# A change to a kernel

A Trainium2 kernel in raw Bass. Each change is traced through the code before it is run; then its result is given, and at the end why.

## The inputs

From the reference program:

~~~python
kernel_name = 'mk_flamingo_gated_d2_seqx_r8_fbb3c4'
~~~

The reference program's inputs, by name, type and shape:

~~~text
x: float32 [16, 128, 256]
ctx_2048: float32 [16, 128, 256]
g_xattn: float32 [2]
g_ffn: float32 [2]
L0_ffn_W_syn: float32 [1024, 256]
L0_ffn_b_syn: float32 [1024]
L0_ffn_W_out: float32 [256, 1024]
L0_ffn_b_out: float32 [256]
L0_ffn_gamma: float32 [256]
L0_ffn_beta: float32 [256]
L1_xattn_ssm_kernel: float32 [16, 256]
L1_xattn_D: float32 [16]
L1_ffn_gate_w: float32 [64, 256]
L1_ffn_w_gate_up: float32 [64, 352, 256]
L1_ffn_w_down: float32 [64, 256, 176]
L1_ffn_ws_gate_up: float32 [704, 256]
L1_ffn_ws_down: float32 [256, 352]
~~~

## The kernel

This version passes the check below. Parts that the changes do not touch are left out, as marked.

~~~python
import concourse.bass as bass
from concourse import mybir
from contextlib import ExitStack
def build(nc, x, ctxn, ctxT, ctxH, toep, gates_in, wsynT, woutT, bsyn, bout, gamma, beta, ssm_D,
          gateT, wexp, wd1, wsgu, wsd, out):
    f32, bf16, i32, u32 = mybir.dt.float32, mybir.dt.bfloat16, mybir.dt.int32, mybir.dt.uint32
    ALU = mybir.AluOpType
    ACT = mybir.ActivationFunctionType
    AX = mybir.AxisListType
    P = 128
    NT = 16
    D = 256
    N = 1024
# ... lines 14 to 20 left out
    SIG = 13.3
    DENS = N * 0.1755
# ... lines 23 to 39 left out
    with ExitStack() as ctx:
        def sb(name, shape, dt=f32):
            return ctx.enter_context(nc.sbuf_tensor(name, shape, dt))
        def sem(name):
            return ctx.enter_context(nc.semaphore(name))
        X = sb("X", [P, NT, D])
        Z = sb("Z", [P, NT * N])
        z = Z[:, :].rearrange("p (t n) -> p t n", n=N)
        wraw = Z[:, 0:4 * N].rearrange("p (a n) -> p a n", a=4)
        prods = Z[:, 8448:8448 + 4096].rearrange("p (a n) -> p a n", a=2)
        kv = Z[:, 12544:12544 + 4 * NT * NPR].rearrange("p (a m b r) -> p a m b r", a=2, m=2, b=NT)
        H2 = sb("H2", [P, NT, D])
        OT = H2[:, :, :].rearrange("p b (c d) -> p (b c) d", c=2).rearrange("p (l b) d -> p l b d", l=2)
        qT = sb("qT", [P, 2, NT, P])
        wt = sb("wt", [P, 4, N])
        wsyn = wt[:, 0:2, :]
# ... lines 56 to 58 left out
        attn = hidT[:, 0, :].rearrange("p (a e d) -> p a e d", a=2, e=2)
        qn = hidT[:, 1, 0:512].rearrange("p (a d) -> p a d", a=2)
        vTs = hidT[:, 1, 512:1024].rearrange("p (a e s) -> p a e s", a=2, e=2)
# ... lines 62 to 66 left out
        hs = sb("hs", [P, 2, D])
        hTs = sb("hTs", [P, 2, 2, P])
        bsyn_b = sb("bsyn_b", [P, N])
        bout_b = sb("bout_b", [P, D])
        gam_b = sb("gam_b", [P, D])
        bet_b = sb("bet_b", [P, D])
        D_b = sb("D_b", [P, NH])
        ident = sb("ident", [P, P])
        onesf = sb("onesf", [P, P])
        neghalf = sb("neghalf", [P, NT])
# ... lines 77 to 87 stand in the diff
        rsum = sb("rsum", [P, 2])
        wabs = sb("wabs", [P, 2])
        wsc = sb("wsc", [P, 2])
        wcut = sb("wcut", [P, 2])
        wneg = sb("wneg", [P, 2])
        spread = sb("spread", [P, 2])
# ... lines 94 to 173 left out
        psum = ctx.enter_context(nc.psum_tensor("psum", [P, 8, 512], f32))
        banks = [psum[:, i, :] for i in range(8)]
        pT, pA, pC, pY = banks[0:2], banks[2:4], banks[4:6], banks[6:8]
        r_turn, r_log = banks[0], banks[1]
# ... lines 178 to 184 stand in the diff
        w_ready = sem("w_ready")
        wabs_ready = sem("wabs_ready")
        wsum_done = sem("wsum_done")
# ... lines 188 to 193 stand in the diff
        attn_ready = sem("attn_ready")
        v_scaled = sem("v_scaled")
        pv_done = sem("pv_done")
        x1_done = sem("x1_done")
        hs_ready = sem("hs_ready")
        hT_full = sem("hT_full")
        hT_ready = sem("hT_ready")
        z_done = sem("z_done")
        z_ready = sem("z_ready")
        h2b_done = sem("h2b_done")
# ... lines 204 to 207 left out
        bad_ready = sem("bad_ready")
        bad_done = sem("bad_done")
        hid_ready = sem("hid_ready")
# ... lines 211 to 218 stand in the diff
        tdiag_ready = sem("tdiag_ready")
        kv_ready = sem("kv_ready")
        conv_done = sem("conv_done")
# ... lines 222 to 226 left out
        x3_done = sem("x3_done")
        out_done = sem("out_done")
        v_step = sem("v_step")
# ... lines 230 to 286 left out
        ctx_in = [sem("ctx_in0"), sem("ctx_in1")]
        head_in = [sem("head_in0"), sem("head_in1")]
# ... lines 289 to 301 stand in the diff
            def load_ctx(b, par):
                sp.dma_start(ctx_s[:, par, :], ctxn[b]).then_inc(ctx_in[par], 16)
                sp.dma_start(ctxT_s[:, par], ctxT[b].rearrange("(k p) s -> p k s", p=P)).then_inc(ctx_in[par], 16)
            load_ctx(0, 0)
            load_ctx(1, 1)
            with sp.Fori(1, NT // 2) as i:
                for par in range(2):
                    b = 2 * i + par
                    sp.wait_ge(sc_done, b - 1)
                    sp.wait_ge(v_scaled, b - 1)
                    alone(sp, "sp")
# ... lines 313 to 330 left out
            def load_weights(e, s, done):
                sp.dma_start(w_sb[:, s, :], wexp[e]).then_inc(done, 16)
                sp.dma_start(wd1_sb[:, s, :], wd1[e]).then_inc(done, 16)
# ... lines 334 to 352 left out
            with sp.Fori(0, n) as b:
# ... lines 354 to 357 left out
                sp.dma_start(xs_sb[:, 0, 0, :], xs_rows[bass.ds(row, P), :]).then_inc(o_x, 16)
# ... lines 359 to 361 left out
            for q in range(2):
                for j in range(2):
                    if (q, j) == (0, 0):
                        sp.wait_ge(o_add, 16 * n)
                        alone(sp, "sp")
# ... lines 367 to 372 left out
            for c in range(4):
                sp.wait_ge(sum_done, c + 1)
                sp.dma_start(out[4 * c:4 * c + 4].rearrange("t p d -> p t d"), X[:, 4 * c:4 * c + 4, :]).then_inc(out_done, 16)
            sp.wait_ge(out_done, 64)
        @block.gpsimd
# ... lines 378 to 383 stand in the diff
                               base=0, pattern=[[-1, P]], channel_multiplier=1)
            pool.iota(iota9[:, :], pattern=[[1, 9]], base=0, channel_multiplier=0,
                      allow_small_or_imprecise_dtypes=True).then_inc(consts, 1)
            def pow_half(n):
                pool.wait_ge(var_ready, n)
                pool.tensor_tensor(rstd[:, :], mv[:, :, 1], neghalf[:, :], ALU.pow).then_inc(rstd_ready, 1)
# ... lines 390 to 402 left out
            pow_half(1)
            for a_ in acc:
                for c in range(T // P // 8):
                    pool.dma_start(a_[8 * c * P:8 * (c + 1) * P, :].rearrange("(p r) d -> p r d", r=8),
                                   fill[:, 0:1, 0:D].to_broadcast([P, 8, D])).then_inc(zeroed, 16)
                pool.dma_start(a_[T:T + P, :], fill[:, 0, 0:D]).then_inc(zeroed, 16)
            pool.wait_ge(zeroed, 16 * 12)
            pool.iota(fill[:, :, CT:CT + 1], pattern=[[0, 2], [0, 1]], base=T, channel_multiplier=1,
                      allow_small_or_imprecise_dtypes=True).then_inc(c_done, 1)
            pool.wait_ge(c_done, 1)
# ... lines 413 to 425 stand in the diff
                    pool.wait_ge(conv_done, h - 1)
                at = 0
                for d in range(HD):
                    m = pool.tensor_tensor(kv[:, par, :, :, at:at + HD - d], ctxH_s[:, par, :, :, 0:HD - d],
                                           ctxH_s[:, par, :, :, d:HD], ALU.mult)
                    at += HD - d
# ... lines 432 to 435 left out
            with pool.Fori(1, NH // 2) as i:
                products(2 * i, 0, i, False)
# ... lines 438 to 444 stand in the diff
                    u = 2 * i + par
                    pool.wait_ge(slots_ready, u + 1)
                    for q in range(2):
                        for k in range(K):
                            pool.indirect_dma_start(
                                out=xs_rows[:, :],
                                out_offset=bass.IndirectOffsetOnAxis(ap=slot[:, 2 * u + q, k:k + 1], axis=0),
# ... lines 452 to 455 left out
            with pool.Fori(0, n) as b:
# ... lines 457 to 460 left out
            def add_rows(i, s, first):
                e, turn = 4 * i + s, 2 * i + s // 2
                pool.wait_ge(y_ready, e + 1)
                alone(pool, "pool")
                for j in range(2):
                    if not (first and s < 2):
                        pool.wait_ge(added[s % 2][j], 16 * turn)
# ... lines 468 to 477 left out
            with pool.Fori(0, n) as b:
                pool.wait_ge(o_yr, b + 2)
                alone(pool, "pool")
                pool.indirect_dma_start(
                    out=acc[0][:, :], out_offset=bass.IndirectOffsetOnAxis(ap=toki[:, 0, 0:1], axis=0),
                    in_=y_sb[:, 0, 0, :], in_offset=None, compute_op=ALU.add).then_inc(o_add, 16)
                pool.wait_ge(o_add, 16 * b + 16)
                alone(pool, "pool")
# ... lines 486 to 598 stand in the diff
                pe.wait_ge(tdiag_ready, h + 1)
                if not first:
                    pe.wait_ge(o3_ready, 2 * h - 2)
                for g in range(2):
                    r = [kv[:, par, m_, 8 * g:8 * g + 8, :].rearrange("p b r -> p (b r)") for m_ in range(2)]
                    w = 8 * NPR
                    pe.matmul(psum[:, 4 * par + g, 0:w], tdiag[:, par, :], r[0], start=True, stop=True)
                    pe.matmul(psum[:, 4 * par + 2 + g, 0:w], toep_s[:, par, 1, :], r[0], start=True, stop=False)
                    m = pe.matmul(psum[:, 4 * par + 2 + g, 0:w], tdiag[:, par, :], r[1], start=False, stop=True)
# ... lines 608 to 626 left out
            for b in range(NT):
                if b >= 4:
                    pe.wait_ge(x3_done, b - 3)
# ... lines 630 to 632 left out
            pe.wait_ge(x3_done, NT)
# ... lines 634 to 736 left out
            with pe.Fori(0, n) as b:
# ... lines 738 to 752 left out
                pe.matmul(pY[0][:, 0:D], hid0[:, 0, 0:P], wd0_sb[:, 0, :], start=True, stop=False)
                pe.matmul(pY[0][:, 0:D], hid1[:, 0, 0:P], wd1_sb[:, 0, :], start=False, stop=True).then_inc(o_y, 1)
        @block.scalar
        def _(act):
            for dst, src, n in ((gates, gates_in, 4), (bsyn_b, bsyn, N), (bout_b, bout, D), (gam_b, gamma, D),
                                (bet_b, beta, D), (D_b, ssm_D, NH)):
# ... lines 759 to 787 stand in the diff
                with act.Fori(NTD, NT) as t:
                    m = act.activation(ajunk[:, t - NTD, :], z[:, t, :], ACT.Sign, bias=nthr[:, bass.ds(t, 1)],
# ... lines 790 to 816 stand in the diff
                    act.activation(OT[:, l, :, bass.ds(h * HD, HD)],
                                       psum[:, 4 * par + l, OS:OS + P].rearrange("p (b j) -> p b j", j=HD), ACT.Copy).then_inc(o3_ready, 1)
            with act.Fori(0, NH // 2) as i:
                keep_sums(2 * i, 0)
                keep_sums(2 * i + 1, 1)
            with act.Fori(0, NPAIR // 2) as i:
                for par in range(2):
                    u = 2 * i + par
                    act.wait_ge(rT_full, u + 1)
                    act.activation(xT[:, par], r_turn[:, :].rearrange("p (k c) -> p k c", k=2), ACT.Copy).then_inc(rT_ready, 1)
# ... lines 827 to 835 left out
            def evac(e, par, first):
# ... lines 837 to 839 left out
                act.activation(xT[:, par], pT[par][:, :].rearrange("p (k c) -> p k c", k=2), ACT.Copy).then_inc(xT_ready, 1)
# ... lines 841 to 862 left out
            with act.Fori(0, n) as b:
                act.wait_ge(o_T, b + 1)
                act.activation(xT[:, 0, :, 0:P], pT[0][:, 0:CAP].rearrange("p (k c) -> p k c", k=2), ACT.Copy).then_inc(o_Tr, 1)
# ... lines 866 to 869 left out
        def _(dve):
            v = {"at": 0, "k": 0}
            def link(ins):
                v["k"] += 1
                ins.then_inc(v_step, 1)
                dve.wait_ge(v_step, v["at"] + v["k"])
            def loop_in(i0, per):
                v["save"] = v["at"] + v["k"]
                return v["save"]
            def tiles(lo_, hi_, per, body):
                start = v["at"] + v["k"]
                with dve.Fori(lo_, hi_) as i:
                    v["at"], v["k"] = start + (i - lo_) * per, 0
# ... lines 883 to 995 stand in the diff
            dve.tensor_scalar(nthr[:, :], thr[:, :], -1.0, None, ALU.mult).then_inc(thr_ready, 1)
            def count(t, at):
                return dve.tensor_scalar(junk[:, t, :], z[:, t, :], at[:, bass.ds(t, 1)], 0.0, ALU.is_ge, ALU.add,
                                         accum_out=cnt[:, bass.ds(t, 1)])
            for r in range(ROUNDS):
                with dve.Fori(0, NTD) as t:
# ... lines 1002 to 1004 left out
                link(dve.tensor_scalar(cnt[:, NTD:NT], cnt[:, NTD:NT], 0.5, N / 2.0, ALU.mult, ALU.add))
                dve.tensor_scalar(up[:, :], cnt[:, :], float(TOPK), None, ALU.is_gt)
# ... lines 1007 to 1034 left out
            with dve.Fori(NTD, NT) as t:
                dve.tensor_scalar(junk[:, t - NTD, :], z[:, t, :], hi[:, bass.ds(t, 1)], 0.0, ALU.is_ge, ALU.add,
                                  accum_out=chi[:, bass.ds(t, 1)]).then_inc(l_step, 1)
            dve.wait_ge(l_step, NTD * ROUNDS + NT - NTD)
            def keep_max(i):
                for par in range(2):
                    t = 2 * i + par
                    dve.scalar_tensor_tensor(hidden[:, par, :], z[:, t, :], hi[:, bass.ds(t, 1)], z[:, t, :],
                                             ALU.is_lt, ALU.mult).then_inc(masked, 1)
# ... lines 1044 to 1063 left out
            with dve.If(n_bad > 0):
                with dve.Fori(0, NT) as t:
# ... lines 1066 to 1069 left out
                    for q in range((TOPK - 1) // 8):
# ... lines 1071 to 1074 left out
                        alone(dve, "dve")
# ... lines 1076 to 1078 left out
                    alone(dve, "dve")
                    dve.max(m8[:, 0, :], hidden[:, 0, :]).then_inc(p_step, 1)
                    k += 1
                    assert k == steps
                    dve.wait_ge(p_step, 2 + t * steps + k)
                    dve.tensor_copy(thr[:, bass.ds(t, 1)], m8[:, 0, (TOPK - 1) % 8:(TOPK - 1) % 8 + 1])
# ... lines 1085 to 1135 stand in the diff
                    dve.wait_ge(conv_done, h - 1)
                dve.scalar_tensor_tensor(tdiag[:, par, :], ident[:, :], D_b[:, bass.ds(h, 1)], toep_s[:, par, 0, :], ALU.mult, ALU.add).then_inc(tdiag_ready, 1)
            def times_q(h, par):
                dve.wait_ge(conv_done, h + 1)
                R = prods[:, par, :].rearrange("p (g b j s) -> p g b j s", g=4, b=8, j=HD)
                Y = psum[:, 4 * par:4 * par + 4, 0:8 * NPR].rearrange("p g (b r) -> p g b r", r=NPR)
                at = 0
                for d in range(HD):
                    n = HD - d
                    y = Y[:, :, :, at:at + n]
                    q0 = qT[:, :, :, bass.ds(h * HD, n)].rearrange("p l (g b) i -> p (l g) b i", g=2)
# ... lines 1147 to 1155 left out
            dve.wait_ge(qT_ready, NT)
# ... lines 1157 to 1159 left out
            with dve.Fori(1, NH // 2) as i:
                diag(2 * i, 0, i, False)
                times_q(2 * i - 1, 1)
                diag(2 * i + 1, 1, i, False)
                times_q(2 * i, 0)
            times_q(NH - 1, 1)
# ... lines 1166 to 1175 stand in the diff
                for q in range(2):
                    dve.tensor_scalar(hst[:, par, q, :], X[:, 2 * u + q, :], mv[:, 2 * u + q, 0:1], rstd[:, bass.ds(2 * u + q, 1)], ALU.subtract, ALU.mult)
                    m = dve.tensor_scalar(H[:, 2 * u + q, 0:D], X[:, 2 * u + q, :], mv[:, 2 * u + q, 0:1], rstd[:, bass.ds(2 * u + q, 1)], ALU.subtract, ALU.mult)
                m.then_inc(h_ready, 1)
            def route(u, par):
                dve.wait_ge(logits_done, u + 1)
                link(dve.tensor_copy(lg[:, :, :], r_log[:, 0:2 * E].rearrange("p (q e) -> p q e", q=2)))
                alone(dve, "dve")
# ... lines 1184 to 1195 left out
                dve.tensor_reduce(mask[:, :, :], oh[:, :, :, :].rearrange("p q k e -> p q e k"), AX.X, ALU.max).then_inc(mask_ready, 1)
# ... lines 1197 to 1266 left out
            with dve.Fori(0, n) as b:
                dve.tensor_copy(gcol[:, :], gidx[:, bass.ds(b, 1)]).then_inc(gcol_ready, 1)
                dve.wait_ge(padded, 16 * b + 16)
                alone(dve, "dve")
            def weights(i, s, first):
                e, par, turn = 4 * i + s, s % 2, 2 * i + s // 2
                dve.wait_ge(xs_in[s], 16 * i + 16)
                if not first:
                    dve.wait_ge(added[par][0], 16 * turn - 16)
                    dve.wait_ge(added[par][1], 16 * turn - 16)
# ... lines 1277 to 1313 left out
            with dve.Fori(0, n) as b:
                dve.tensor_copy(ovcol[:, 0:1], rows_f[:, 2, bass.ds(b, 1)]).then_inc(o_col, 1)
# ... lines 1316 to 1326 left out
                dve.tensor_scalar(y_sb[:, 0, 0, :], pY[0][:, 0:D], wtok[:, 0, 0:1], None, ALU.mult).then_inc(o_yr, 1)
# ... lines 1328 to 1383 left out
~~~

## The check

Each version is built for the chip and then run in the instruction-level simulator with its race detector on. The run must end, and the outputs must be finite and agree with the reference within bounds. A version can fail by a data race, a semaphore race, a deadlock, NaN or inf, wrong values, a read of memory that it has not written, or a refusal by the build. The simulator fills memory that was never written with NaN and refuses most reads of bytes that still belong to an earlier tile. The race detector takes semaphore waits and drains, with what follows from them, as order. Queue order serves between TensorE's matmuls and transposes, except in the row-tile case below; on another engine it does not order a compute instruction's write after an earlier compute instruction's read, whatever the distance. It also counts as data races, when nothing orders them, two engines on one PSUM bank and 32-partition quadrant, reads included; two matmuls from different row tiles of one tiling mode into one bank and quadrant; and two Pool instructions in which different Q7 cores both read or both write the same 16 partitions, the cores being counted from each operand's start partition. A wait on an engine's compute instruction covers its earlier compute instructions. Most reads of SBUF or PSUM bytes last written under another tensor's name are refused, padding included.

## Change 1, to the kernel above

~~~diff
--- before.py
+++ after.py
@@ -77,11 +77,11 @@
         iota9 = sb("iota9", [P, 9])
         gates = sb("gates", [P, 4])
         tg = sb("tg", [P, 4])
-        stats = sb("stats", [P, 6])
+        stats = sb("stats", [P, NT, 6])
+        eps2 = sb("eps2", [P, 2])
         mv = sb("mv", [P, NT, 2])
-        mvt = sb("mvt", [P, 2])
+        mvt = sb("mvt", [P, NT, 2])
         rstd = sb("rstd", [P, NT])
-        nmr = sb("nmr", [P, NT])
         smax = sb("smax", [P, 2])
         nsmax = sb("nsmax", [P, 2, 2])
         asum = sb("asum", [P, 2, 2])
@@ -178,7 +178,7 @@
         s_up, s_y = banks[2:5], banks[5:7]
         junk = qT[:, :, :, :].rearrange("p l b i -> p (l b i)").bitcast(bf16).rearrange("p (t n) -> p t n", n=N)
         ajunk = hh[:, :, :].rearrange("p a n -> p (a n)").bitcast(bf16).rearrange("p (t n) -> p t n", n=N)
-        x_in = sem("x_in")
+        x_in = [sem(f"x_in{c}") for c in range(4)]
         small_in = sem("small_in")
         wraw_in = sem("wraw_in")
         consts = sem("consts")
@@ -188,6 +188,9 @@
         tg_ready = sem("tg_ready")
         var_ready = sem("var_ready")
         rstd_ready = sem("rstd_ready")
+        var2_ready, rstd2_ready = sem("var2_ready"), sem("rstd2_ready")
+        var3_ready, rstd3_ready = sem("var3_ready"), sem("rstd3_ready")
+        var4_ready, rstd4_ready = sem("var4_ready"), sem("rstd4_ready")
         qn_ready = sem("qn_ready")
         sc_done = sem("sc_done")
         smax_ready = sem("smax_ready")
@@ -211,8 +214,6 @@
         hidT_full = sem("hidT_full")
         hidT_ready = sem("hidT_ready")
         o_done = sem("o_done")
-        y0_done = sem("y0_done")
-        yn_ready = sem("yn_ready")
         qs_ready = sem("qs_ready")
         qT_full = sem("qT_full")
         qT_ready = sem("qT_ready")
@@ -289,13 +290,26 @@
         tick = {n: sem("tick_" + n) for n in ("pool", "dve", "sp", "pe", "act")}
         def alone(eng, name):
             eng.sem_inc(tick[name], 1)
+        def there(t):
+            return type(t) is not int or 0 <= t < NT
+        def later(t):
+            return type(t) is not int or t >= 2
+        EARLY, LATE = 6, NT - 2
+        def pipeline(eng, first, last, body):
+            for b in range(first, EARLY):
+                body(b, b % 2)
+            with eng.Fori(EARLY // 2, LATE // 2) as i:
+                body(2 * i, 0)
+                body(2 * i + 1, 1)
+            for b in range(LATE, last + 1):
+                body(b, b % 2)
         block = ctx.enter_context(nc.Block())
         def bc(ap, n):
             return ap.rearrange("(a n) -> a n", a=1).to_broadcast([P, n])
         @block.sync
         def _(sp):
             for c in range(4):
-                sp.dma_start(X[:, 4 * c:4 * c + 4, :], x[4 * c:4 * c + 4].rearrange("b p d -> p b d")).then_inc(x_in, 16)
+                sp.dma_start(X[:, 4 * c:4 * c + 4, :], x[4 * c:4 * c + 4].rearrange("b p d -> p b d")).then_inc(x_in[c], 16)
             sp.dma_start(wraw[:, 0:2, :], wsynT.rearrange("(k p) n -> p k n", p=P)).then_inc(wraw_in, 16)
             sp.dma_start(wraw[:, 2:4, :].rearrange("p a n -> p (a n)").rearrange("p (c d) -> p c d", c=8),
                          woutT.rearrange("(c p) d -> p c d", p=P)).then_inc(wraw_in, 16)
@@ -378,6 +392,8 @@
         def _(pool):
             pool.memset(ident[:, :], 0.0)
             pool.memset(onesf[:, :], 1.0)
+            pool.memset(eps2[:, 0:1], 0.0)
+            pool.memset(eps2[:, 1:2], 1e-5)
             pool.memset(neghalf[:, :], -0.5).then_inc(p_step, 1)
             pool.wait_ge(p_step, 1)
             pool.affine_select(out=ident[:, :], in_=ident[:, :], compare_op=ALU.not_equal, fill=1.0,
@@ -413,13 +429,24 @@
             with pool.Fori(0, E) as i:
                 pool.dma_start(rows_v[i, 0:CAP, :].rearrange("(p b) d -> p (b d)", b=2),
                                fill[:, :, :].rearrange("p b d -> p (b d)")).then_inc(filled, 16)
-            pow_half(2)
-            with pool.Fori(0, NT) as b:
-                pool.wait_ge(hs_ready, b + 1)
-                pool.tensor_tensor(H2[:, b, :], H2[:, b, :], bout_b[:, :], ALU.add)
-                pool.tensor_tensor(X[:, b, :], X[:, b, :], bet_b[:, :], ALU.add).then_inc(h2b_done, 1)
-            pow_half(3)
-            pow_half(4)
+            def pow_tile(t, ready, done):
+                pool.wait_ge(ready, t + 1)
+                alone(pool, "pool")
+                pool.tensor_tensor(rstd[:, bass.ds(t, 1)], mv[:, t, 1:2], neghalf[:, 0:1], ALU.pow).then_inc(done, 1)
+            def first_blocks(b, par):
+                if there(b - 1):
+                    pow_tile(b - 1, var2_ready, rstd2_ready)
+                if there(b - 2):
+                    pool.wait_ge(hs_ready, b - 1)
+                    pool.tensor_tensor(H2[:, b - 2, :], hs[:, par, :], bout_b[:, :], ALU.add)
+                    pool.tensor_tensor(X[:, b - 2, :], X[:, b - 2, :], bet_b[:, :], ALU.add).then_inc(h2b_done, 1)
+            pipeline(pool, 1, NT + 1, first_blocks)
+            def norms(b, par):
+                if there(b):
+                    pow_tile(b, var3_ready, rstd3_ready)
+                if there(b - 1):
+                    pow_tile(b - 1, var4_ready, rstd4_ready)
+            pipeline(pool, 0, NT, norms)
             def products(h, par, i, first):
                 pool.wait_ge(head_in[par], 32 * i + 32)
                 if not first:
@@ -438,7 +465,7 @@
                 products(2 * i + 1, 1, i, False)
             pool.iota(H[:, :, CT:CT + 1], pattern=[[P, NT], [0, 1]], base=0, channel_multiplier=1, allow_small_or_imprecise_dtypes=True)
             pool.memset(H[:, :, CW + K:ROW], 0.0).then_inc(c_done, 1)
-            pow_half(5)
+            pow_half(2)
             pool.wait_ge(filled, 16 * E)
             for i in range(NPAIR // 2):
                 for par in range(2):
@@ -486,113 +513,85 @@
         @block.tensor
         def _(pe):
             pe.wait_ge(consts, 1)
-            pe.wait_ge(wabs_ready, 1)
-            pe.matmul(psum[:, 7, 0:2], onesf[:, :], wabs[:, :], start=True, stop=True).then_inc(wsum_done, 1)
-            def scores(b, par, i, first):
-                pe.wait_ge(ctx_in[par], 32 * i + 32)
+            def scores(b, par):
+                pe.wait_ge(ctx_in[par], 16 * (b - par) + 32)
                 pe.wait_ge(qn_ready, b + 1)
-                if not first:
+                if later(b):
                     pe.wait_ge(attn_ready, b - 1)
                 for e in range(2):
                     m = pe.matmul(psum[:, par, e * D:(e + 1) * D], ctx_s[:, par, e * P:(e + 1) * P], qn[:, par, :],
                                   start=True, stop=True)
                 m.then_inc(sc_done, 1)
-            def mix(b, par, first):
+            def mix(b, par):
                 pe.wait_ge(attn_ready, b + 1)
                 pe.wait_ge(v_scaled, b + 1)
-                if not first:
-                    pe.wait_ge(x1_done, b - 1)
+                if later(b + 1):
+                    pe.wait_ge(x1_done, b)
                 for e in range(2):
-                    m = pe.matmul(psum[:, 2 + par, 0:D], vTs[:, par, e, :], attn[:, par, e, :], start=(e == 0), stop=(e == 1))
+                    m = pe.matmul(psum[:, 2, 0:D], vTs[:, par, e, :], attn[:, par, e, :], start=(e == 0), stop=(e == 1))
                 m.then_inc(pv_done, 1)
-            scores(0, 0, 0, True)
-            scores(1, 1, 0, True)
-            mix(0, 0, True)
-            with pe.Fori(1, NT // 2) as i:
-                scores(2 * i, 0, i, False)
-                mix(2 * i - 1, 1, False) if False else None
-                pe.wait_ge(attn_ready, 2 * i)
-                pe.wait_ge(v_scaled, 2 * i)
-                for e in range(2):
-                    m = pe.matmul(psum[:, 3, 0:D], vTs[:, 1, e, :], attn[:, 1, e, :], start=(e == 0), stop=(e == 1))
-                m.then_inc(pv_done, 1)
-                scores(2 * i + 1, 1, i, False)
-                mix(2 * i, 0, False)
-            mix(NT - 1, 1, False)
-            def turn(b, par, first):
+            def turn(b, par):
                 pe.wait_ge(hs_ready, b + 1)
-                if not first:
-                    pe.wait_ge(hT_ready, b - 1)
+                if later(b + 1):
+                    pe.wait_ge(hT_ready, b)
                 for k in range(2):
-                    m = pe.transpose(psum[:, par, k * P:(k + 1) * P], hs[:, par, k * P:(k + 1) * P], ident[:, :])
+                    m = pe.transpose(psum[:, 3, k * P:(k + 1) * P], hs[:, par, k * P:(k + 1) * P], ident[:, :])
                 m.then_inc(hT_full, 1)
-            def expand(b, par, first):
+            def expand(b, par):
                 pe.wait_ge(hT_ready, b + 1)
-                if not first:
+                if later(b):
                     pe.wait_ge(z_ready, b - 1)
                 for c in range(2):
                     for k in range(2):
-                        m = pe.matmul(psum[:, 2 + 2 * par + c, :], hTs[:, par, k, :], wsyn[:, k, c * 512:(c + 1) * 512],
+                        m = pe.matmul(psum[:, 4 + 2 * par + c, :], hTs[:, par, k, :], wsyn[:, k, c * 512:(c + 1) * 512],
                                       start=(k == 0), stop=(k == 1))
                 m.then_inc(z_done, 1)
-            pe.wait_ge(w_ready, 1)
-            pe.wait_ge(x1_done, NT)
-            turn(0, 0, True)
-            turn(1, 1, True)
-            expand(0, 0, True)
-            turn(2, 0, False)
-            expand(1, 1, True)
-            with pe.Fori(1, NT // 2 - 1) as i:
-                turn(2 * i + 1, 1, False)
-                expand(2 * i, 0, False)
-                turn(2 * i + 2, 0, False)
-                expand(2 * i + 1, 1, False)
-            turn(NT - 1, 1, False)
-            expand(NT - 2, 0, False)
-            expand(NT - 1, 1, False)
+            def first_blocks(b, par):
+                if type(b) is int and b == 3:
+                    pe.wait_ge(wabs_ready, 1)
+                    pe.matmul(psum[:, 7, 0:2], onesf[:, :], wabs[:, :], start=True, stop=True).then_inc(wsum_done, 1)
+                    pe.wait_ge(w_ready, 1)
+                if there(b - 3):
+                    expand(b - 3, 1 - par)
+                if there(b + 1):
+                    scores(b + 1, 1 - par)
+                if there(b):
+                    mix(b, par)
+                if there(b - 2):
+                    turn(b - 2, par)
+            pipeline(pe, -1, NT + 2, first_blocks)
             pe.wait_ge(bad_ready, 1)
             pe.matmul(psum[:, 0, 0:1], onesf[:, :], bad[:, :], start=True, stop=True).then_inc(bad_done, 1)
-            def turn_hidden(b, par, first):
+            def turn_hidden(b, par):
                 pe.wait_ge(hid_ready, b + 1)
-                if not first:
+                if later(b):
                     pe.wait_ge(hidT_ready, b - 1)
                 for c in range(8):
                     m = pe.transpose(psum[:, 2 + 2 * par + c // 4, (c % 4) * P:(c % 4 + 1) * P],
                                      hidden[:, par, c * P:(c + 1) * P], ident[:, :])
                 m.then_inc(hidT_full, 1)
-            def project(b, par, first):
+            def project(b, par):
                 pe.wait_ge(hidT_ready, b + 1)
-                if not first:
-                    pe.wait_ge(y0_done, b - 1)
+                if later(b):
+                    pe.wait_ge(var3_ready, b - 1)
                 for c in range(8):
                     m = pe.matmul(psum[:, par, 0:D], hidT[:, par, c * P:(c + 1) * P], wout[:, c, :], start=(c == 0), stop=(c == 7))
                 m.then_inc(o_done, 1)
-            turn_hidden(0, 0, True)
-            turn_hidden(1, 1, True)
-            project(0, 0, True)
-            turn_hidden(2, 0, False)
-            project(1, 1, True)
-            with pe.Fori(1, NT // 2 - 1) as i:
-                turn_hidden(2 * i + 1, 1, False)
-                project(2 * i, 0, False)
-                turn_hidden(2 * i + 2, 0, False)
-                project(2 * i + 1, 1, False)
-            turn_hidden(NT - 1, 1, False)
-            project(NT - 2, 0, False)
-            project(NT - 1, 1, False)
-            pe.wait_ge(y0_done, NT)
-            def turn_q(b, par, first):
+            def turn_q(b, par):
                 pe.wait_ge(qs_ready, b + 1)
-                if not first:
+                if later(b):
                     pe.wait_ge(qT_ready, b - 1)
                 for k in range(2):
-                    m = pe.transpose(psum[:, par, k * P:(k + 1) * P], hs[:, par, k * P:(k + 1) * P], ident[:, :])
+                    m = pe.transpose(psum[:, 6 + par, k * P:(k + 1) * P], hs[:, par, k * P:(k + 1) * P], ident[:, :])
                 m.then_inc(qT_full, 1)
-            turn_q(0, 0, True)
-            turn_q(1, 1, True)
-            with pe.Fori(1, NT // 2) as i:
-                turn_q(2 * i, 0, False)
-                turn_q(2 * i + 1, 1, False)
+            def second_block(b, par):
+                if there(b + 1):
+                    turn_hidden(b + 1, 1 - par)
+                if there(b):
+                    project(b, par)
+                if there(b - 3):
+                    turn_q(b - 3, 1 - par)
+            pipeline(pe, -1, NT + 2, second_block)
             pe.wait_ge(qT_ready, NT)
             def conv(h, par, first):
                 pe.wait_ge(kv_ready, h + 1)
@@ -759,29 +758,25 @@
                 act.dma_start(dst[:, :], bc(src, n)).then_inc(small_in, 16)
             act.wait_ge(small_in, 96)
             act.activation(tg[:, :], gates[:, :], ACT.Tanh).then_inc(tg_ready, 1)
-            def soft(b, par, first):
+            def soft(b, par):
                 act.wait_ge(smax_ready, b + 1)
-                if not first:
+                if later(b):
                     act.wait_ge(pv_done, b - 1)
                 for e in range(2):
                     m = act.activation(attn[:, par, e, :], psum[:, par, e * D:(e + 1) * D], ACT.Exp,
                                        bias=nsmax[:, par, e:e + 1], scale=1.0 / 16, accum_out=asum[:, par, e:e + 1])
                 m.then_inc(attn_ready, 1)
-            soft(0, 0, True)
-            soft(1, 1, True)
-            with act.Fori(1, NT // 2) as i:
-                soft(2 * i, 0, False)
-                soft(2 * i + 1, 1, False)
-            def evac_h(b, par, first):
+            def evac_h(b, par):
                 act.wait_ge(hT_full, b + 1)
-                if not first:
+                if later(b):
                     act.wait_ge(z_done, b - 1)
-                act.activation(hTs[:, par], psum[:, par, 0:D].rearrange("p (k c) -> p k c", k=2), ACT.Copy).then_inc(hT_ready, 1)
-            evac_h(0, 0, True)
-            evac_h(1, 1, True)
-            with act.Fori(1, NT // 2) as i:
-                evac_h(2 * i, 0, False)
-                evac_h(2 * i + 1, 1, False)
+                act.activation(hTs[:, par], psum[:, 3, 0:D].rearrange("p (k c) -> p k c", k=2), ACT.Copy).then_inc(hT_ready, 1)
+            def first_blocks(b, par):
+                if there(b):
+                    soft(b, par)
+                if there(b - 2):
+                    evac_h(b - 2, par)
+            pipeline(act, 0, NT + 1, first_blocks)
             act.wait_ge(z_ready, NT)
             for r in range(ROUNDS):
                 act.wait_ge(thr_ready, r + 1)
@@ -790,27 +785,21 @@
                                        accum_out=cnt[:, bass.ds(t, 1)])
                     m.then_inc(cnt_done, 1)
                 act.wait_ge(cnt_done, (NT - NTD) * (r + 1))
-            def evac_hidden(b, par, first):
+            def evac_hidden(b, par):
                 act.wait_ge(hidT_full, b + 1)
-                if not first:
+                if later(b):
                     act.wait_ge(o_done, b - 1)
                 act.activation(hidT[:, par, :].rearrange("p (a n) -> p a n", a=2), psum[:, 2 + 2 * par:4 + 2 * par, :],
                                ACT.Copy).then_inc(hidT_ready, 1)
-            evac_hidden(0, 0, True)
-            evac_hidden(1, 1, True)
-            with act.Fori(1, NT // 2) as i:
-                evac_hidden(2 * i, 0, False)
-                evac_hidden(2 * i + 1, 1, False)
-            act.wait_ge(yn_ready, 1)
-            with act.Fori(0, NT) as t:
-                act.activation(H2[:, t, :], H2[:, t, :], ACT.Identity, bias=nmr[:, bass.ds(t, 1)],
-                               scale=rstd[:, bass.ds(t, 1)]).then_inc(yn_ready, 1)
             def evac_q(b, par):
                 act.wait_ge(qT_full, b + 1)
-                act.activation(qT[:, :, b, :], psum[:, par, 0:D].rearrange("p (k c) -> p k c", k=2), ACT.Copy).then_inc(qT_ready, 1)
-            with act.Fori(0, NT // 2) as i:
-                evac_q(2 * i, 0)
-                evac_q(2 * i + 1, 1)
+                act.activation(qT[:, :, b, :], psum[:, 6 + par, 0:D].rearrange("p (k c) -> p k c", k=2), ACT.Copy).then_inc(qT_ready, 1)
+            def second_block(b, par):
+                if there(b + 1):
+                    evac_hidden(b + 1, 1 - par)
+                if there(b - 3):
+                    evac_q(b - 3, 1 - par)
+            pipeline(act, -1, NT + 2, second_block)
             def keep_sums(h, par):
                 for l in range(2):
                     act.wait_ge(osum_done, 2 * h + l + 1)
@@ -883,113 +872,106 @@
                     body(i)
                     assert v["k"] == per, (v["k"], per)
                 v["at"], v["k"] = start + (hi_ - lo_) * per, 0
-            def moments(src, t, signal=None):
+            def run(first, last, body):
+                with dve.Fori(first, last) as t:
+                    body(t).then_inc(v_step, 1)
+                v["k"] += last - first
+                dve.wait_ge(v_step, v["at"] + v["k"])
+            def moments(src, t, signal):
                 alone(dve, "dve")
-                link(dve.bn_stats(stats[:, :], src))
+                link(dve.bn_stats(stats[:, 0, :], src))
                 alone(dve, "dve")
-                link(dve.bn_aggr(mvt[:, :], stats[:, :]))
-                m = dve.tensor_copy(mv[:, t, :], mvt[:, :])
-                if signal:
-                    m.then_inc(signal, 1)
-                else:
-                    link(m)
-            def variance(n):
-                dve.tensor_scalar(mv[:, :, 1], mv[:, :, 1], 1e-5, None, ALU.add).then_inc(var_ready, 1)
-            dve.wait_ge(x_in, 64)
-            tiles(0, NT, 3, lambda t: moments(X[:, t, :], t))
-            variance(1)
-            dve.wait_ge(wraw_in, 32)
-            dve.tensor_reduce(wabs[:, 0:1], wraw[:, 0:2, :], AX.XY, ALU.add, apply_absolute_value=True)
-            dve.tensor_reduce(wabs[:, 1:2], wraw[:, 2:4, :], AX.XY, ALU.add, apply_absolute_value=True).then_inc(wabs_ready, 1)
-            dve.wait_ge(wsum_done, 1)
-            link(dve.tensor_scalar(wsc[:, :], psum[:, 7, 0:2], 1.0 / (D * N), None, ALU.mult))
-            link(dve.tensor_scalar(wcut[:, :], wsc[:, :], 1e-8, 0.5, ALU.add, ALU.mult))
-            link(dve.tensor_scalar(wneg[:, :], wcut[:, :], -1.0, None, ALU.mult))
-            for w in range(2):
-                link(dve.tensor_scalar(wt[:, 2 * w:2 * w + 2, :], wraw[:, 2 * w:2 * w + 2, :], wneg[:, w:w + 1], None, ALU.is_lt))
-                m = dve.scalar_tensor_tensor(wt[:, 2 * w:2 * w + 2, :], wraw[:, 2 * w:2 * w + 2, :], wcut[:, w:w + 1],
-                                             wt[:, 2 * w:2 * w + 2, :], ALU.is_gt, ALU.subtract)
-            m.then_inc(w_ready, 1)
+                link(dve.bn_aggr(mvt[:, 0, :], stats[:, 0, :]))
+                dve.tensor_tensor(mv[:, t, :], mvt[:, 0, :], eps2[:, :], ALU.add).then_inc(signal, 1)
+            def all_moments(src, arrived=None):
+                for c in range(4):
+                    if arrived:
+                        dve.wait_ge(arrived[c], 16)
+                        alone(dve, "dve")
+                    run(4 * c, 4 * c + 4, lambda t: dve.bn_stats(stats[:, t, :], src[:, t, :]))
+                alone(dve, "dve")
+                for t in range(NT):
+                    m = dve.bn_aggr(mvt[:, t, :], stats[:, t, :])
+                link(m)
+                dve.tensor_tensor(mv[:, :, :], mvt[:, :, :], eps2[:, None, :].to_broadcast([P, NT, 2]), ALU.add).then_inc(var_ready, 1)
+            dve.wait_ge(consts, 1)
+            all_moments(X, x_in)
             dve.wait_ge(small_in, 96)
             dve.wait_ge(tg_ready, 1)
             dve.tensor_scalar(gam_b[:, :], gam_b[:, :], tg[:, 1:2], None, ALU.mult)
             dve.tensor_scalar(bet_b[:, :], bet_b[:, :], tg[:, 1:2], None, ALU.mult)
-            link(dve.tensor_scalar(spread[:, 0:1], wsc[:, 0:1], SIG, None, ALU.mult))
-            dve.tensor_scalar(spread[:, 1:2], spread[:, 0:1], 1.0 / DENS, None, ALU.mult)
+            def ternary():
+                dve.wait_ge(wraw_in, 32)
+                dve.tensor_reduce(wabs[:, 0:1], wraw[:, 0:2, :], AX.XY, ALU.add, apply_absolute_value=True)
+                dve.tensor_reduce(wabs[:, 1:2], wraw[:, 2:4, :], AX.XY, ALU.add, apply_absolute_value=True).then_inc(wabs_ready, 1)
+                dve.wait_ge(wsum_done, 1)
+                link(dve.tensor_scalar(wsc[:, :], psum[:, 7, 0:2], 1.0 / (D * N), None, ALU.mult))
+                link(dve.tensor_scalar(wcut[:, :], wsc[:, :], 1e-8, 0.5, ALU.add, ALU.mult))
+                link(dve.tensor_scalar(wneg[:, :], wcut[:, :], -1.0, None, ALU.mult))
+                for w in range(2):
+                    link(dve.tensor_scalar(wt[:, 2 * w:2 * w + 2, :], wraw[:, 2 * w:2 * w + 2, :], wneg[:, w:w + 1], None, ALU.is_lt))
+                    m = dve.scalar_tensor_tensor(wt[:, 2 * w:2 * w + 2, :], wraw[:, 2 * w:2 * w + 2, :], wcut[:, w:w + 1],
+                                                 wt[:, 2 * w:2 * w + 2, :], ALU.is_gt, ALU.subtract)
+                m.then_inc(w_ready, 1)
+                link(dve.tensor_scalar(spread[:, 0:1], wsc[:, 0:1], SIG, None, ALU.mult))
+                dve.tensor_scalar(spread[:, 1:2], spread[:, 0:1], 1.0 / DENS, None, ALU.mult)
             dve.wait_ge(rstd_ready, 1)
-            dve.wait_ge(consts, 1)
-            def query(b, par, first):
-                if not first:
+            def query(b, par):
+                if later(b):
                     dve.wait_ge(sc_done, b - 1)
                 dve.tensor_scalar(qn[:, par, :], X[:, b, :], mv[:, b, 0:1], rstd[:, bass.ds(b, 1)], ALU.subtract, ALU.mult).then_inc(qn_ready, 1)
             def highest(b, par):
                 dve.wait_ge(sc_done, b + 1)
                 link(dve.tensor_reduce(smax[:, :], psum[:, par, :].rearrange("p (e d) -> p e d", e=2), AX.X, ALU.max))
                 dve.tensor_scalar(nsmax[:, par, :], smax[:, :], -1.0 / 16, None, ALU.mult).then_inc(smax_ready, 1)
-            def scale_v(b, par, i):
+            def scale_v(b, par):
                 dve.wait_ge(attn_ready, b + 1)
-                dve.wait_ge(ctx_in[par], 32 * i + 32)
+                dve.wait_ge(ctx_in[par], 16 * (b - par) + 32)
                 link(dve.reciprocal(rsum[:, :], asum[:, par, :]))
                 for e in range(2):
                     m = dve.tensor_scalar(vTs[:, par, e, :], ctxT_s[:, par, e, :], rsum[:, e:e + 1], None, ALU.mult)
                 m.then_inc(v_scaled, 1)
             def add1(b, par):
                 dve.wait_ge(pv_done, b + 1)
-                m = dve.scalar_tensor_tensor(X[:, b, :], psum[:, 2 + par, 0:D], tg[:, 0:1], X[:, b, :], ALU.mult, ALU.add)
+                m = dve.scalar_tensor_tensor(X[:, b, :], psum[:, 2, 0:D], tg[:, 0:1], X[:, b, :], ALU.mult, ALU.add)
                 m.then_inc(x1_done, 1)
                 dve.wait_ge(x1_done, b + 1)
-            query(0, 0, True)
-            query(1, 1, True)
-            highest(0, 0)
-            scale_v(0, 0, 0)
-            query(2, 0, False)
-            highest(1, 1)
-            add1(0, 0)
-            moments(X[:, 0, :], 0)
-            scale_v(1, 1, 0)
-            query(3, 1, False)
-            def first_pair(i):
-                for par in range(2):
-                    b = 2 * i + par
-                    highest(b, par)
-                    add1(b - 1, 1 - par)
-                    moments(X[:, b - 1, :], b - 1)
-                    scale_v(b, par, i)
-                    query(b + 2, par, False)
-            tiles(1, NT // 2 - 1, 10, first_pair)
-            for par in range(2):
-                b = NT - 2 + par
-                highest(b, par)
-                add1(b - 1, 1 - par)
-                moments(X[:, b - 1, :], b - 1)
-                scale_v(b, par, NT // 2 - 1)
-            add1(NT - 1, 1)
-            moments(X[:, NT - 1, :], NT - 1)
-            variance(2)
-            dve.wait_ge(rstd_ready, 2)
-            def norm_h(b, par, first):
-                if not first:
+                moments(X[:, b, :], b, var2_ready)
+            def norm_h(b, par):
+                dve.wait_ge(rstd2_ready, b + 1)
+                if later(b):
                     dve.wait_ge(hT_full, b - 1)
-                dve.tensor_scalar(hs[:, par, :], X[:, b, :], mv[:, b, 0:1], rstd[:, bass.ds(b, 1)], ALU.subtract, ALU.mult)
-                dve.tensor_scalar(H2[:, b, :], X[:, b, :], mv[:, b, 0:1], rstd[:, bass.ds(b, 1)], ALU.subtract, ALU.mult).then_inc(hs_ready, 1)
+                    dve.wait_ge(h2b_done, b - 1)
+                dve.tensor_scalar(hs[:, par, :], X[:, b, :], mv[:, b, 0:1], rstd[:, bass.ds(b, 1)], ALU.subtract, ALU.mult).then_inc(hs_ready, 1)
             def keep_z(b, par):
                 dve.wait_ge(z_done, b + 1)
-                dve.scalar_tensor_tensor(z[:, b, :].rearrange("p (a n) -> p a n", a=2), psum[:, 2 + 2 * par:4 + 2 * par, :], wsc[:, 0:1],
+                dve.scalar_tensor_tensor(z[:, b, :].rearrange("p (a n) -> p a n", a=2), psum[:, 4 + 2 * par:6 + 2 * par, :], wsc[:, 0:1],
                                          bsyn_b[:, :].rearrange("p (a n) -> p a n", a=2), ALU.mult, ALU.add).then_inc(z_ready, 1)
-            norm_h(0, 0, True)
-            norm_h(1, 1, True)
-            norm_h(2, 0, False)
-            keep_z(0, 0)
-            def z_pair(i):
-                norm_h(2 * i + 1, 1, False)
-                keep_z(2 * i - 1, 1)
-                norm_h(2 * i + 2, 0, False)
-                keep_z(2 * i, 0)
-            tiles(1, NT // 2 - 1, 0, z_pair)
-            norm_h(NT - 1, 1, False)
-            keep_z(NT - 3, 1)
-            keep_z(NT - 2, 0)
-            keep_z(NT - 1, 1)
+            def first_blocks(b, par):
+                if type(b) is int and b == 3:
+                    ternary()
+                if there(b):
+                    highest(b, par)
+                if there(b - 1):
+                    add1(b - 1, 1 - par)
+                if there(b - 4):
+                    keep_z(b - 4, par)
+                if there(b):
+                    scale_v(b, par)
+                if there(b + 2):
+                    query(b + 2, par)
+                if there(b - 2):
+                    norm_h(b - 2, par)
+            def dve_pipeline(first, last, per, body):
+                for b in range(first, EARLY):
+                    body(b, b % 2)
+                def pair(i):
+                    body(2 * i, 0)
+                    body(2 * i + 1, 1)
+                tiles(EARLY // 2, LATE // 2, per, pair)
+                for b in range(LATE, last + 1):
+                    body(b, b % 2)
+            dve_pipeline(-2, NT + 3, 8, first_blocks)
             dve.wait_ge(z_ready, NT)
             link(dve.memset(thr[:, :], 1.2817))
             link(dve.tensor_scalar(thr[:, :], thr[:, :], spread[:, 0:1], None, ALU.mult))
@@ -1085,51 +1067,35 @@
                 dve.memset(t1[:, :], 0.0)
             dve.memset(t1[:, :], 0.0)
             link(dve.tensor_scalar(thr[:, :], thr[:, :], 0.0, None, ALU.max))
-            def make_hidden(b, par, first):
-                if not first:
+            def make_hidden(b, par):
+                if later(b):
                     dve.wait_ge(hidT_full, b - 1)
                 dve.scalar_tensor_tensor(hidden[:, par, :], z[:, b, :], thr[:, bass.ds(b, 1)], z[:, b, :], ALU.is_ge, ALU.mult).then_inc(hid_ready, 1)
             def residual(b, par):
                 dve.wait_ge(o_done, b + 1)
                 dve.wait_ge(h2b_done, b + 1)
                 link(dve.scalar_tensor_tensor(H2[:, b, :], psum[:, par, 0:D], wsc[:, 1:2], H2[:, b, :], ALU.mult, ALU.add))
-                moments(H2[:, b, :], b, y0_done)
-            make_hidden(0, 0, True)
-            make_hidden(1, 1, True)
-            make_hidden(2, 0, False)
-            residual(0, 0)
-            def hid_pair(i):
-                make_hidden(2 * i + 1, 1, False)
-                residual(2 * i - 1, 1)
-                make_hidden(2 * i + 2, 0, False)
-                residual(2 * i, 0)
-            tiles(1, NT // 2 - 1, 6, hid_pair)
-            make_hidden(NT - 1, 1, False)
-            residual(NT - 3, 1)
-            residual(NT - 2, 0)
-            residual(NT - 1, 1)
-            dve.wait_ge(y0_done, NT)
-            variance(3)
-            dve.wait_ge(rstd_ready, 3)
-            dve.scalar_tensor_tensor(nmr[:, :], mv[:, :, 0], -1.0, rstd[:, :], ALU.mult, ALU.mult).then_inc(yn_ready, 1)
-            def add2(t):
-                dve.wait_ge(yn_ready, t + 2)
-                link(dve.tensor_tensor(H2[:, t, :], H2[:, t, :], gam_b[:, :], ALU.mult))
-                link(dve.tensor_tensor(X[:, t, :], X[:, t, :], H2[:, t, :], ALU.add))
-                moments(X[:, t, :], t)
-            tiles(0, NT, 5, add2)
-            variance(4)
-            dve.wait_ge(rstd_ready, 4)
-            def query3(b, par, first):
-                if not first:
+                moments(H2[:, b, :], b, var3_ready)
+            def add2(b):
+                dve.wait_ge(rstd3_ready, b + 1)
+                link(dve.scalar_tensor_tensor(H2[:, b, :], H2[:, b, :], mv[:, b, 0:1], gam_b[:, :], ALU.subtract, ALU.mult))
+                link(dve.scalar_tensor_tensor(X[:, b, :], H2[:, b, :], rstd[:, bass.ds(b, 1)], X[:, b, :], ALU.mult, ALU.add))
+                moments(X[:, b, :], b, var4_ready)
+            def query3(b, par):
+                dve.wait_ge(rstd4_ready, b + 1)
+                if later(b):
                     dve.wait_ge(qT_full, b - 1)
                 dve.tensor_scalar(hs[:, par, :], X[:, b, :], mv[:, b, 0:1], rstd[:, bass.ds(b, 1)], ALU.subtract, ALU.mult).then_inc(qs_ready, 1)
-            query3(0, 0, True)
-            query3(1, 1, True)
-            def q_pair(i):
-                query3(2 * i, 0, False)
-                query3(2 * i + 1, 1, False)
-            tiles(1, NT // 2, 0, q_pair)
+            def second_block(b, par):
+                if there(b + 2):
+                    make_hidden(b + 2, par)
+                if there(b):
+                    residual(b, par)
+                if there(b - 1):
+                    add2(b - 1)
+                if there(b - 2):
+                    query3(b - 2, par)
+            dve_pipeline(-2, NT + 1, 14, second_block)
             def diag(h, par, i, first):
                 dve.wait_ge(head_in[par], 32 * i + 32)
                 if not first:
@@ -1166,10 +1132,9 @@
             for b in range(NT):
                 dve.wait_ge(o3T_done, b + 1)
                 dve.scalar_tensor_tensor(X[:, b, :], psum[:, b % 4, 0:D], tg[:, 2:3], X[:, b, :], ALU.mult, ALU.add).then_inc(x3_done, 1)
-                dve.wait_ge(x3_done, b + 1)
-                moments(X[:, b, :], b)
-            variance(5)
-            dve.wait_ge(rstd_ready, 5)
+            dve.wait_ge(x3_done, NT)
+            all_moments(X)
+            dve.wait_ge(rstd_ready, 2)
             dve.wait_ge(c_done, 2)
             R = 22
             def normalise(u, par):
~~~

### Trace

1. Hunks in order.
- Buffers: `stats` becomes [P, NT, 6], `mvt` [P, NT, 2]; `eps2` [P, 2] is new; `nmr` goes.
- Semaphores: `x_in` becomes four; `var2..4_ready` and `rstd2..4_ready` are added; `y0_done` and `yn_ready` go.
- Helpers: `there`, `later`, `pipeline` (python trips up to 5, Fori i = 3..6 for b = 6..13, python trips from 14).
- SP: one `x_in[c]` per chunk.
- Pool: memsets of `eps2`; per-tile `pow_tile`; `H2 = hs + bout_b`; `pow_half(5)` becomes `pow_half(2)`.
- PE: scores, mix, turn and expand merged (banks 0-1, 2, 3, 4-7); turn_hidden, project and turn_q merged (banks 2-5, 0-1, 6-7).
- ACT: the same merging; the Identity pass goes.
- DVE: new `run`, `moments`, `all_moments`, `ternary`; two merged pipelines; new final moments.

2. First moments. `run` adds 4 increments per chunk and waits for `v["at"] + v["k"]`, so 4, 8, 12, 16. Only DVE increments `v_step`. The 16 `bn_aggr` follow that wait, and `link(m)` covers all of them. `mv = mvt + eps2` gives mean + 0 and variance + 1e-5, both shaped [P, NT, 2] after the broadcast. Is `eps2` written in time? The Pool memsets precede the `p_step` wait and the iota that increments `consts`; DVE has `dve.wait_ge(consts, 1)`. Each chunk of X waits for its own 16. Closed.

3. Per-tile `moments`: `bn_stats` and `bn_aggr` are linked, the add is only signalled. Can the next `bn_aggr` overwrite `mvt[:, 0, :]` under that add? Between them stands the next linked `bn_stats`, issued after the add, and a wait on an instruction covers earlier ones. `mv[:, t, :]` is read next only after `rstd2/3/4_ready`, whose Pool producer waited for the signal. `rstd[:, t]` is rewritten only after `varK_ready`, issued by DVE behind its last read of the old value. Closed.

4. Link counts. First pipeline, one body: `highest` 1, `moments` 2, `scale_v` 1, so 4; a pair gives 8, as passed. Second: `residual` 1 + 2, `add2` 2 + 2, so 7; a pair gives 14, as passed. `ternary` runs only for integer b == 3, outside `tiles`.

5. Deadlock in the first pipeline. DVE: b = -2 and -1 issue query(0), query(1). PE at -1 does scores(0), at 0 scores(1) and mix(0). DVE at 0: highest(0), scale_v(0) after soft(0), query(2) with `sc_done` 1. DVE at 1: add1(0) after mix(0). DVE at 2: norm_h(0) needs `rstd2_ready` 1, from Pool trip 1, fed by add1(0).
At b = 3 DVE stands in `ternary` for `wsum_done`. PE trip 2 must finish first: scores(3) needs `qn_ready` 4 (DVE trip 1), mix(2) needs `v_scaled` 3 and `x1_done` 2 (trip 2), turn(0) needs `hs_ready` 1 (trip 2). All are issued before `ternary`, so PE reaches `wabs_ready`, then `w_ready`.
Middle trip b = 8: highest(8) needs PE trip 7, that is expand(4) (`hT_ready` 5 from ACT trip 6; `z_ready` 3 from DVE trip 6), then scores(8). mix(7) needs `v_scaled` 8 and `x1_done` 7 from DVE trip 7. keep_z(4) needs expand(4). soft(8) follows evac_h(5), fed by turn(5) of PE trip 7. norm_h(6) needs Pool's pow of tile 6, fed by add1(6) in DVE trip 7, and `h2b_done` 5, Pool trip 6. No cycle.
Last trips: turn(15) at PE 17, evac_h(15) at ACT 17, expand(15) at PE 18, keep_z(15) at DVE 19, the add of tile 15 at Pool 17. All 16 tiles are covered.

6. Context loads: `16 * (b - par) + 32` is 32 for b = 0, 1 and 64 for b = 2, 3, matching two 16s per load. SP reloads on `sc_done` and `v_scaled` of b - 1, both reached with no need of the reload. Closed.

7. PSUM banks, first pipeline. scores(b) rewrites bank b % 2 after `attn_ready` b - 1; soft(b-2) had waited for the DVE maximum. mix(b) rewrites bank 2 after `x1_done` b, thus after add1(b-1). turn(b) rewrites bank 3 after `hT_ready` b. expand(b) waits `z_ready` b - 1. Bank 7 also takes the weight sum: DVE reads it before `w_ready`, and expand(1) comes after that wait. The Trainium skill counts reads against reads as collisions too; banks 0-1 have DVE then ACT, ordered by `smax_ready`. Closed.

8. SBUF in the new overlap. keep_z(0..3) writes `Z[:, 0:4 * N]`, which is `wraw`. Its last readers are the `wt` instructions in `ternary`, followed by a linked `spread` instruction, so the reads are finished. `hs[par]` now has two readers, PE and Pool; norm_h waits `hT_full` b - 1 and `h2b_done` b - 1. `X[b]` is changed by Pool only after `hs_ready` b + 1, after norm_h's read. `bout_b` and scaled `bet_b` reach Pool through `hs_ready`, behind DVE's `small_in` wait. `asum[par]` is rewritten by soft(b) after `smax_ready` b + 1, behind scale_v(b-2). `nsmax[par]` is rewritten after DVE waited `attn_ready` b. vTs follow from `pv_done` through soft. Where `ctx_s`, `ctxT_s`, `hh` and `hidden` lie is left out; the printed lines show no overlap.

9. Deadlock in the second pipeline. DVE at -2, -1: make_hidden(0), (1). PE -1 does turn_hidden(0); make_hidden(2) needs `hidT_full` 1. residual(0) needs project(0) at PE 0, behind turn_hidden(1), fed at DVE -1.
At b = 8: project(8) needs evac_hidden(8) at ACT 7 and `var3_ready` 7 (residual(6)). add2(7) needs Pool pow3(7), after residual(7) of DVE trip 7. Pool trip 7 then does pow4(6), needing add2(6) of DVE trip 7; query3(6) uses it. turn_q(5) at PE 8 needs query3(5), DVE trip 7. No cycle. Ends: query3(15) at 17, turn_q and evac_q(15) at 18.

10. Races there. Does query3(0) overwrite `hs[0]` while Pool still reads it for tile 14? residual has then waited only for `h2b_done` 3, which does not settle it. But query3(0) waits `rstd4_ready` 1, a Pool instruction behind all `first_blocks` adds, so it closes. project rewrites bank b % 2 after `var3_ready` b - 1, behind residual's read. turn_q uses banks 6-7, last read by keep_z(15), long finished. turn_hidden waits `hidT_ready` b - 1.
`kv` in Z: Pool reaches `products` after `var4_ready` 16, behind the last make_hidden on DVE. conv's banks 0-7 are covered by `qT_ready` NT and `tdiag_ready`.

11. Arithmetic. `add2` gives `(H2 - mean) * gam_b`, then times `rstd` plus X, which already holds `bet_b`. This equals the removed path. The final `all_moments(X)` follows `x3_done` NT; `var_ready` reaches 2 and `pow_half(2)` answers with `rstd_ready` 2, as waited.

12. Legality. Pool operands are all SBUF with start partition 0, so the Q7 cores match. Each VectorE instruction has at most one PSUM tensor. `eps2[:, None, :]` relies on indexing by None, whose builder code is not printed. SBUF grows by 90·4 + 2·4 + 30·4 − 16·4 = 424 bytes, semaphores by about seven; the totals cannot be formed.

13. No fault survives. The riskiest new access is query3's write of `hs` against Pool's late reads, closed by `dve.wait_ge(rstd4_ready, b + 1)`; next is keep_z over `wraw`, closed by the link in `ternary`. What remains open is unprinted aliasing. The forecast is a pass.

Verdict before the run: it passes the check (chance of passing: 82 in 100).

### Result

The version passed the check.

## Why change 1 passed

A near version deadlocked:

~~~text
DeadlockException: Deadlock detected!
simulate(): machine quiescent with 19 timeline(s) still parked — deadlock:
  Core 0: PE waits for DVE, DVE waits for PE.
  The program has branches, so an instruction said to be still to come may never run.
  Core 0: PE is stuck at I-1135 (Matmult, kernel.py:517): wabs_ready (Sem108) is 0 and must be >= 1. DVE I-2804 (TensorReduce, kernel.py:906) would add 1, but comes 35 instructions after I-2745, where DVE is stuck.
  Core 0: DVE is stuck at I-2745 (TensorReduce, kernel.py:925): sc_done (Sem120) i
~~~

From that version to this one:

~~~diff
--- before.py
+++ after.py
@@ -514,6 +514,4 @@
         def _(pe):
             pe.wait_ge(consts, 1)
-            pe.wait_ge(wabs_ready, 1)
-            pe.matmul(psum[:, 7, 0:2], onesf[:, :], wabs[:, :], start=True, stop=True).then_inc(wsum_done, 1)
             def scores(b, par):
                 pe.wait_ge(ctx_in[par], 16 * (b - par) + 32)
@@ -551,4 +549,6 @@
             def first_blocks(b, par):
                 if type(b) is int and b == 3:
+                    pe.wait_ge(wabs_ready, 1)
+                    pe.matmul(psum[:, 7, 0:2], onesf[:, :], wabs[:, :], start=True, stop=True).then_inc(wsum_done, 1)
                     pe.wait_ge(w_ready, 1)
                 if there(b - 3):
~~~

The easiest place to break was the weight sum's handshake, because the change moves `ternary()` from ahead of the DVE pipeline into its trip `b == 3`. In the near version PE kept `pe.wait_ge(wabs_ready, 1)` ahead of every `scores`. The message has PE stuck at I-1135 with `wabs_ready` 0, and DVE stuck at I-2745, a TensorReduce waiting on `sc_done`. DVE I-2804, which would add the 1, comes 35 instructions later. I-2745 is likely the reduce in `highest(0, 0)`, since PE had issued no `scores`.

The passing version puts the wait and its matmul inside PE's `if type(b) is int and b == 3:`. Before that point PE needs from DVE at most `qn_ready` 4, `v_scaled` 3, `x1_done` 2 and `hs_ready` 1. All of these come from DVE trips up to 2, ahead of `ternary()`.

In the original kernel the same early PE wait was safe, because DVE incremented `wabs_ready` before its first wait on `sc_done`.

The deciding rule comes from the code and the message: an engine held at a wait issues nothing behind it, so no wait may need an increment that the other engine issues only after waiting for something that the first issues behind that wait.

Bank 7, shared with `expand(1)`, is kept safe by `pe.wait_ge(w_ready, 1)`.

On a chip. No chip run of this version is shown, and a pass in the simulator leaves that open.

The trace in hindsight. The forecast was right. Step 5 decided it: it placed PE's `wabs_ready` wait after PE trip 2 and matched each need to a DVE trip. The recounts agree: 8 and 14 links per pair; tile 15 expanded at PE trip 18 and kept at DVE trip 19; 360 + 8 + 120 − 64 = 424 bytes; 3 + 6 − 2 = 7 more semaphores.

Three points rested on left-out lines: that only DVE increments `v_step` (step 2), where `ctx_s`, `ctxT_s`, `hh` and `hidden` lie (step 8), and the space totals (step 12). The pass settles the space totals and the `eps2[:, None, :]` indexing for this build, and shows no aliasing fault in the simulator.

To carry over. When a block that answers another engine is moved into a software pipeline, move the partner's wait to a matching trip, and check that everything the partner issues before it depends only on trips ahead of the block.
